# A change to a kernel

A Trainium2 kernel in raw Bass for eight cores. Each change is traced through the code before it is run; then its result is given, and at the end why.

## The inputs

From the reference program:

~~~python
kernel_name = 'mk_sandwich_d2_jaxref_1024_8b6366'
~~~

The reference program's inputs, by name, type and shape, before any split over the cores:

~~~text
L0_attn_x: float32 [8, 2048, 1024]
L0_attn_wq: float32 [1024, 1024]
L0_attn_bq: float32 [1024]
L0_attn_wk: float32 [1024, 1024]
L0_attn_bk: float32 [1024]
L0_attn_wv: float32 [1024, 1024]
L0_attn_bv: float32 [1024]
L0_attn_wo: float32 [1024, 1024]
L0_attn_bo: float32 [1024]
L0_ffn_Wqkv: float32 [6, 1024, 3072]
L0_ffn_q_scale: float32 [6, 64]
L0_ffn_k_scale: float32 [6, 64]
L0_ffn_Wo: float32 [6, 1024, 1024]
L0_ffn_ln_g: float32 [6, 1024]
L0_ffn_ln_b: float32 [6, 1024]
L0_ffn_W1: float32 [6, 1024, 5460]
L0_ffn_b1: float32 [6, 5460]
L0_ffn_W2: float32 [6, 2730, 1024]
L0_ffn_b2: float32 [6, 1024]
L1_attn_w_qkv: float32 [1024, 3072]
L1_attn_w_out: float32 [1024, 1024]
L1_attn_bandha_gate: float32 [16, 8]
L1_ffn_G1_R: float32 [1, 32, 4, 32]
L1_ffn_G2_R: float32 [4, 16, 1, 16]
L1_ffn_G1_I: float32 [1, 32, 4, 32]
L1_ffn_G2_I: float32 [4, 16, 1, 16]
L1_ffn_bias_real: float32 [512]
L1_ffn_bias_imag: float32 [512]
~~~

## The kernel

This version passes the check below. Parts that the changes do not touch are left out, as marked.

~~~python
import numpy as np
import concourse.bass as bass
import concourse.mybir as mybir
from concourse.bass_utils import run_bass_kernel_spmd
AF = mybir.ActivationFunctionType
OP = mybir.AluOpType
AX = mybir.AxisListType
F32 = mybir.dt.float32
BF16 = mybir.dt.bfloat16
N = 2048
D = 1024
NCH = 8
# ... lines 13 to 19 left out
class Tally:
# ... lines 21 to 24 left out
    def up(self, sem, key, by=1):
        self.count[sem] = self.count.get(sem, 0) + by
        self.new[key] = self.count[sem]
    def now(self, sem):
        return self.count.get(sem, 0)
    def at(self, *key):
        if self.table is None:
            return 1
        return self.table[key]
# ... lines 34 to 81 left out
def host_b3_inputs(inp):
# ... lines 83 to 86 left out
    def build_AB(G1, G2):
        A = np.zeros((4, 512, 512), f)
        B = np.zeros((4, 512, 512), f)
        for c in range(4):
            G1c = G1[0, :, c, :]
            G2c = G2[c, :, 0, :]
            for g in range(16):
                A[c, np.arange(32)[:, None] * 16 + g, np.arange(32)[None, :] * 16 + g] = G1c
            for b in range(32):
                B[c, b * 16 + np.arange(16)[:, None], b * 16 + np.arange(16)[None, :]] = G2c.T
        return np.ascontiguousarray(A), np.ascontiguousarray(B)
# ... lines 98 to 138 left out
    kk, mm = w.shape[-2:]
# ... lines 140 to 144 left out
def place(nc, table):
    k = Kern()
    k.nc = nc
    k.T = Tally(table)
# ... lines 149 to 155 left out
    def at(name, shape, dt, off):
        assert off + size(shape, dt) <= k.limit, name
        return nc.alloc_sbuf_tensor_at(name, shape, dt, offset=off)
# ... lines 159 to 208 left out
    k.lnhx = [xh(k, 0, 0, 1024), k.lnx[:, 0:1024]]
# ... lines 210 to 278 left out
    k.mm = nc.alloc_semaphore("mm")
# ... lines 280 to 313 left out
def xf(k, c, shifted, a, b):
    base = c * CW + 1 - (1 if shifted and c >= 4 else 0)
    return k.xT[:, base + a: base + b]
# ... lines 317 to 328 left out
def ln_act(k, e, tag, kind):
    T = k.T
    bf = kind in ("pre", "postx")
    for c in range(NCH):
        if c:
            e.wait_ge(k.mm, T.at(tag, "stat", c - 1, NIT - 1))
        if bf:
            src = xf(k, c, False, 0, N)
            T.up("act", (tag, "xs", c), 1)
            e.activation(k.lnx[:, :], src, AF.Copy).then_inc(k.act, 1)
        else:
            src = k.subout[:, c * N:(c + 1) * N]
        T.up("act", (tag, "sq", c))
        e.activation(k.lnq[:, :], src, AF.Square).then_inc(k.act, 1)
    immc = k.C["immc"]
    for it in range(NIT):
        e.wait_ge(k.mm, T.at(tag, "stat", NCH - 1, it))
# ... lines 346 to 355 left out
def ln_pe(k, e, tag, kind):
    T = k.T
    for c in range(NCH):
        e.wait_ge(k.act, T.at(tag, "sq", c))
        for it in range(NIT):
# ... lines 361 to 363 left out
            T.up("mm", (tag, "stat", c, it))
# ... lines 365 to 374 left out
def ln_dve(k, e, tag, kind, out_xT=False, gate=None):
    T = k.T
# ... lines 377 to 387 left out
    for i, (c, it) in enumerate(ln_order(kind)):
        tb = k.ln_tmp[i % 2]
        s0, s1 = it * 512, it * 512 + 512
        if kind == "post":
            src = k.subout[:, c * N + s0:c * N + s1]
        else:
            src = xf(k, c, False, s0, s1)
        if i == 0:
            e.wait_ge(k.mm, T.at(tag, "rM", NIT - 1))
        else:
            e.wait_ge(k.dve, T.now("dve"))
        T.up("dve", (tag, "scale", c, it))
        e.tensor_tensor(tb[:, :], src, half_bank(k, it), OP.mult).then_inc(k.dve, 1)
        e.wait_ge(k.dve, T.now("dve"))
        if kind == "pre":
# ... lines 403 to 405 left out
            if out_xT:
# ... lines 407 to 409 left out
                e.tensor_tensor(xf(k, c, False, s0, s1), tb[:, :], k.psm[it][:, :],
                                OP.subtract).then_inc(k.dve, 1)
        else:
# ... lines 413 to 415 left out
            e.wait_ge(k.dve, T.now("dve"))
            T.up("dve", (tag, "out", i))
            e.tensor_tensor(xf(k, c, False, s0, s1), tb[:, :], k.xo[i % 2][:, :], OP.add).then_inc(k.dve, 1)
def ln_sp(k, e, tag, kind, resid, scratch):
    T = k.T
    src = resid.rearrange("(c p) n -> p c n", p=128)
    for i, (c, it) in enumerate(ln_order(kind)):
# ... lines 423 to 427 left out
        e.dma_start(out=k.xo[i % 2][:, :], in_=src[:, c, it * 512:(it + 1) * 512]).then_inc(
            (k.xo0_in, k.xo1_in)[i % 2], 16)
def outproj_pool(k, e, tag, wo, strips_free, first, last):
    T = k.T
# ... lines 432 to 440 left out
    T = k.T
# ... lines 442 to 468 left out
def outproj_act(k, e, tag, bias):
    T = k.T
    for ec in range(8):
        if bias:
            e.wait_ge(k.dve, T.at(tag, "bo", ec))
        for it in range(NIT):
# ... lines 475 to 479 left out
            else:
                e.activation(dst, bank(k, obank(ec, it)), AF.Copy).then_inc(k.act, 1)
def outproj_dve_bias(k, e, tag):
    T = k.T
# ... lines 484 to 488 left out
    T = k.T
# ... lines 490 to 501 left out
def project_pe(k, e, tag, ln):
    T = k.T
    for n in range(64):
# ... lines 505 to 509 left out
        elif n > 7:
# ... lines 511 to 519 left out
    for n in range(32):
# ... lines 521 to 525 left out
        elif n < 8:
            e.wait_ge(k.act, T.at(tag, "ke", 56 + n))
        elif n % 2:
# ... lines 529 to 536 left out
def project_act(k, e, tag, biased):
    T = k.T
    for c in range(NCH):
        for it in range(NIT):
# ... lines 541 to 546 left out
            else:
                e.activation(dst, bank(k, n % 8), AF.Copy).then_inc(k.act, 1)
    for n in range(0, 32, 2):
# ... lines 550 to 552 left out
        e.activation(k.va[:, sc * 1024 + nh * 512:sc * 1024 + (nh + 1) * 512], bank(k, n % 8),
                     AF.Copy).then_inc(k.act, 1)
def project_dve(k, e, tag, biased):
    T = k.T
# ... lines 557 to 585 left out
    T = k.T
# ... lines 587 to 596 left out
    T = k.T
    _, h, hf = slots[i]
# ... lines 599 to 610 left out
    T = k.T
    _, h, n = slots[i]
    p, jc, hf = i % 2, n // 2, n % 2
# ... lines 614 to 622 left out
    T = k.T
# ... lines 624 to 640 left out
    T = k.T
# ... lines 642 to 656 left out
def b0_act(k, e):
    T = k.T
# ... lines 659 to 684 left out
    e.wait_ge(k.act, T.now("act"))
    ln_act(k, e, "b0ln2", "post")
def b0_rsum_act(k, e, h, it):
    T = k.T
# ... lines 689 to 692 left out
    elif h:
# ... lines 694 to 702 left out
    T = k.T
# ... lines 704 to 713 left out
    T = k.T
# ... lines 715 to 723 left out
    T = k.T
# ... lines 725 to 734 left out
    T = k.T
# ... lines 736 to 743 left out
    T = k.T
# ... lines 745 to 758 left out
    T = k.T
# ... lines 760 to 770 left out
def b0_dve(k, e):
    T = k.T
# ... lines 773 to 787 left out
    e.wait_ge(k.dve, T.now("dve"))
# ... lines 789 to 797 left out
    for h in range(H):
        for g in range(4):
# ... lines 800 to 806 left out
            elif g == 1 and h + 1 < H:
                b0_aug_copy_dve(k, e, h + 1)
            elif g == 3 and h + 1 < H:
# ... lines 810 to 816 left out
    e.wait_ge(k.dve, T.now("dve"))
    ln_dve(k, e, "b0ln2", "post")
def b0_pool(k, e):
    T = k.T
# ... lines 821 to 834 left out
    T = k.T
# ... lines 836 to 845 left out
    T = k.T
# ... lines 847 to 850 left out
def pieces(u, hf, t):
    if u == "A":
        out = [(-2, 0, 128, 0), (0, 0, 384, 128)]
    elif u == "B":
# ... lines 855 to 862 left out
def b1_tables_sp(k, e, l):
    T = k.T
# ... lines 865 to 868 left out
    for hf in range(2):
        if hf:
            e.wait_ge(k.dve, T.at("b1", "qk", l, 0, 7, 3))
        elif l:
# ... lines 873 to 877 left out
    T = k.T
# ... lines 879 to 887 left out
def wv_pool(k, e, l, hf, nh):
    T = k.T
    if hf:
        e.wait_ge(k.mm, T.at("b1", "wo", l, 0, 15))
    elif l:
        e.wait_ge(k.act, T.at("lnh", "gain", l - 1, 1, 15))
# ... lines 894 to 898 left out
def sq_pool(k, e, l, hf, c, g):
    T = k.T
# ... lines 901 to 905 left out
    elif g < 2:
# ... lines 907 to 912 left out
def b1_attn_pool(k, e, l):
    T = k.T
    for hf in range(2):
# ... lines 916 to 920 left out
        for c in range(NCH):
# ... lines 922 to 925 left out
            elif hf == 0:
# ... lines 927 to 937 left out
def proj_pe(k, e, l, hf, c, g):
    T = k.T
# ... lines 940 to 943 left out
    elif hf:
        e.wait_ge(k.dve, T.at("b1", "wor", l, 0, 15))
    elif l:
# ... lines 947 to 956 left out
def n2_pe(k, e, l, hf, c, g):
    T = k.T
    e.wait_ge(k.pool, T.at("b1", "sq", l, hf, c, g))
    if g == 0:
        if c:
            e.wait_ge(k.dve, T.at("b1", "t2", l, hf, c - 1, 3))
        elif hf:
            e.wait_ge(k.dve, T.at("b1", "wor", l, 0, 14))
        elif l:
            e.wait_ge(k.dve, T.at("b1", "w2r", l - 1, 1, 7, 0))
    T.up("mm", ("b1", "n2", l, hf, c, g))
    e.matmul(bank(k, 6)[32 * g:32 * g + 32, :], k.C["nsel"][:, :], k.sq[g % 2][:, :],
             start=True, stop=True).then_inc(k.mm, 1)
def rep_pe(k, e, l, hf, c, g):
    T = k.T
    e.wait_ge(k.act, T.at("b1", "rf", l, hf, c))
    if g:
        e.wait_ge(k.dve, T.at("b1", "t2", l, hf, c, g - 1))
    T.up("mm", ("b1", "rep", l, hf, c, g))
    e.matmul(bank(k, 6), k.C["nrep"][32 * g:32 * g + 32, :], k.rf[32 * g:32 * g + 32, :],
             start=True, stop=True).then_inc(k.mm, 1)
def swap_pe(k, e, l, hf, c, g):
    T = k.T
    e.wait_ge(k.dve, T.at("b1", "t0", l, hf, c, g))
    T.up("mm", ("b1", "swap", l, hf, c, g))
    e.matmul(bank(k, 6), k.C["swap"][:, :], k.t0[g % 2][:, :], start=True, stop=True).then_inc(k.mm, 1)
def vbanks(hf):
    return 4 if hf else 6
def v_pe(k, e, l, hf, n):
    T = k.T
    nh, sc = n // 8, n % 8
    if sc == 0:
        e.wait_ge((k.wv0_in, k.wv1_in)[nh], T.at("b1", "wv", l, hf if nh else 0, nh))
    nb = vbanks(hf)
    if n >= nb:
        e.wait_ge(k.act, T.at("b1", "v", l, hf, n - nb))
    elif hf:
        e.wait_ge(k.dve, T.at("b1", "wor", l, 0, 8 + n))
    elif l:
        e.wait_ge(k.dve, T.at("b1", "w2r", l - 1, 1, 4 + n // 2, n % 2))
    a = hf * 1024 + sc * 128
    for kc in range(NCH):
        i = e.matmul(bank(k, n % nb), xh(k, kc, a, a + 128, True), k.wv[nh][:, kc * 512:(kc + 1) * 512],
                     start=(kc == 0), stop=(kc == NCH - 1))
    T.up("mm", ("b1", "vmm", l, hf, n))
    i.then_inc(k.mm, 1)
def scores_pe(k, e, l, hf, c, t, u):
    T = k.T
    n = unit(c, t, u)
    if n == 0:
        e.wait_ge(k.act, T.at("b1", "v", l, hf, 15))
    elif n > 1:
        e.wait_ge(k.act, T.at("b1", "exp", l, hf, n - 2))
    if u == "A":
        e.wait_ge(k.dve, T.at("b1", "qk", l, hf, c, 2 * t + 1))
    for j, q0, w, o in pieces(u, hf, t):
        for par in range(2):
            r = slice(par * 64, par * 64 + 64)
            kk = 4 * t + j
            key = k.ktail[r, c * 256 + 256 + kk * 128:c * 256 + 384 + kk * 128] if kk < 0 else \
                k.kq[c % 2][r, kk * 128:(kk + 1) * 128]
            q = c * 1024 + t * 512 + q0
            i = e.matmul(bank(k, 2 * (n % 2) + par)[:, o:o + w], key, k.qo[r, q:q + w], start=True, stop=True)
    T.up("mm", ("b1", "st", l, hf, n))
    i.then_inc(k.mm, 1)
def pv_pe(k, e, l, hf, c, t, u):
    T = k.T
    n = unit(c, t, u)
    e.wait_ge(k.dve, T.at("b1", "mask", l, hf, n))
    if u == "A" and c + t == 0 and hf:
        e.wait_ge(k.dve, T.at("lnh", "mr", l, 0, 1))
    if u == "A" and c + t:
        e.wait_ge(k.dve, T.at("b1", "fo", l, hf, c - (t == 0), 1 - t))
    ps = pieces(u, hf, t)
    for i, (j, q0, w, o) in enumerate(ps):
        slot = (hf * 8 + 4 * t + j) % 10
        for out, ones in ((4, False), (5, True)):
            for par in range(2):
                h = 2 * c + par
                lhs = k.C["ones64"][:, :] if ones else k.vt[:, slot * 1024 + h * 64:slot * 1024 + (h + 1) * 64]
                i_ = e.matmul(bank(k, out)[par * 64:par * 64 + 64, q0:q0 + w], lhs,
                              k.E3[n % 3][:, par * 512 + o:par * 512 + o + w],
                              start=(u == "A" and i == 0), stop=(u == "C" and i == len(ps) - 1),
# ... lines 1040 to 1059 stand in the diff
        b = bank(k, 4 + 2 * hf + i)
        e.matmul(b, k.C["statA"][:, :], k.lnhx[hf][:, i * 512:i * 512 + 512], start=(c == 0), stop=False)
        m = e.matmul(b, k.C["statB"][:, :], k.lnhq[hf][:, i * 512:i * 512 + 512], start=False, stop=(c == 7))
    T.up("mm", ("lnh", "stat", l, hf, c))
    m.then_inc(k.mm, 1)
def lnh_chain_act(k, e, l, hf):
    T = k.T
    immc = k.C["immc"]
    e.wait_ge(k.mm, T.at("lnh", "stat", l, hf, 7))
    for i in range(2):
        T.up("act", ("lnh", "msq", l, hf, i))
        e.activation(k.f12[hf][i][0:64, :], bank(k, 4 + 2 * hf + i)[0:64, :], AF.Square,
                     scale=immc[0:64, 2:3]).then_inc(k.act, 1)
    for i in range(2):
        e.wait_ge(k.dve, T.at("lnh", "var", l, hf, i))
        T.up("act", ("lnh", "lnv", l, hf, i))
        e.activation(k.f12[hf][i][0:64, :], k.f12[hf][i][64:128, :], AF.Ln, bias=immc[0:64, 0:1]).then_inc(k.act, 1)
        e.wait_ge(k.act, T.at("lnh", "lnv", l, hf, i))
        T.up("act", ("lnh", "rstd", l, hf, i))
        e.activation(k.f12[hf][i][64:128, :], k.f12[hf][i][0:64, :], AF.Exp, scale=immc[0:64, 1:2]).then_inc(k.act, 1)
def lnh_chain_dve(k, e, l, hf):
    T = k.T
    for i in range(2):
        f, b = k.f12[hf][i], bank(k, 4 + 2 * hf + i)
        e.wait_ge(k.act, T.at("lnh", "msq", l, hf, i))
        T.up("dve", ("lnh", "var", l, hf, i))
        e.scalar_tensor_tensor(f[64:128, :], b[64:128, :], 1.0 / D, f[0:64, :], OP.mult, OP.subtract).then_inc(k.dve, 1)
    for i in range(2):
        f, b = k.f12[hf][i], bank(k, 4 + 2 * hf + i)
        e.wait_ge(k.act, T.at("lnh", "rstd", l, hf, i))
        T.up("dve", ("lnh", "mr", l, hf, i))
        e.scalar_tensor_tensor(f[0:64, :], b[0:64, :], 1.0 / D, f[64:128, :], OP.mult, OP.mult).then_inc(k.dve, 1)
def lnh_banks(k, hf, i):
    b = 6 if hf or i else 4
    return bank(k, b), bank(k, b + 1)
def lnh_rep_pe(k, e, l, hf, i):
    T = k.T
    f = k.f12[hf][i]
    rr, mm = lnh_banks(k, hf, i)
    e.wait_ge(k.dve, T.at("lnh", "mr", l, hf, 1))
    if hf == 0 and i:
        e.wait_ge(k.dve, T.at("b1", "t2", l, 1, 7, 3))
        e.wait_ge(k.act, T.at("b1", "raw", l, 1, 7, 3))
    elif hf == 0:
        e.wait_ge(k.dve, T.at("b1", "fo", l, 1, 7, 1))
    elif i:
        e.wait_ge(k.dve, T.at("lnh", "sub", l, 1, 0, 7))
    e.matmul(rr, k.C["rep64f"][64:128, :], f[64:128, :], start=True, stop=True)
    T.up("mm", ("lnh", "rep", l, hf, i))
    e.matmul(mm, k.C["rep64f"][0:64, :], f[0:64, :], start=True, stop=True).then_inc(k.mm, 1)
def lnh_apply_dve(k, e, l, hf, i, c):
    T = k.T
    n = c + 8 * (i if hf else 1 - i)
    tb = k.gb[hf][n % 4]
    rr, mm = lnh_banks(k, hf, i)
    a = hf * 1024 + i * 512
    if n > 3:
        e.wait_ge(k.act, T.at("lnh", "gain", l, hf, n - 4))
    if c == 0:
        e.wait_ge(k.mm, T.at("lnh", "rep", l, hf, i))
    T.up("dve", ("lnh", "mul", l, hf, i, c))
    e.tensor_tensor(tb[:, :], xf(k, c, True, a, a + 512), rr, OP.mult).then_inc(k.dve, 1)
    e.wait_ge(k.dve, T.at("lnh", "mul", l, hf, i, c))
    T.up("dve", ("lnh", "sub", l, hf, i, c))
    e.tensor_tensor(tb[:, :], tb[:, :], mm, OP.subtract).then_inc(k.dve, 1)
def lnh_gain_act(k, e, l, hf, i, c):
    T = k.T
    n = c + 8 * (i if hf else 1 - i)
    a = hf * 1024 + i * 512
    w = l * NCH + c
    e.wait_ge(k.dve, T.at("lnh", "sub", l, hf, i, c))
    T.up("act", ("lnh", "gain", l, hf, n))
    e.activation(xh(k, c, a, a + 512), k.gb[hf][n % 4][:, :], AF.Identity,
                 bias=k.st["lnb"][:, w:w + 1], scale=k.st["lng"][:, w:w + 1]).then_inc(k.act, 1)
def b1_attn_pe(k, e, l):
    T = k.T
    for hf in range(2):
        for g in range(4):
            proj_pe(k, e, l, hf, 0, g)
            v_pe(k, e, l, hf, g)
        v_pe(k, e, l, hf, 4)
        v_pe(k, e, l, hf, 5)
        if l == 0 and hf == 0:
            e.wait_ge(k.const_in, T.at("const"))
        for g in range(4):
            n2_pe(k, e, l, hf, 0, g)
        v_pe(k, e, l, hf, 6)
# ... lines 1147 to 1153 stand in the diff
            swap_pe(k, e, l, hf, 0, g)
# ... lines 1155 to 1173 stand in the diff
            scores_pe(k, e, l, hf, c, 0, "C")
            if rot:
                rep_pe(k, e, l, hf, c + 1, 0)
            pv_pe(k, e, l, hf, c, 0, "B")
            scores_pe(k, e, l, hf, c, 1, "A")
            if pro:
                proj_pe(k, e, l, hf, c + 2, 1)
            if rot:
                swap_pe(k, e, l, hf, c + 1, 0)
            pv_pe(k, e, l, hf, c, 0, "C")
            if rot:
                rep_pe(k, e, l, hf, c + 1, 1)
            scores_pe(k, e, l, hf, c, 1, "B")
            if pro:
                proj_pe(k, e, l, hf, c + 2, 2)
            if rot:
                swap_pe(k, e, l, hf, c + 1, 1)
            pv_pe(k, e, l, hf, c, 1, "A")
            scores_pe(k, e, l, hf, c, 1, "C")
            if rot:
                rep_pe(k, e, l, hf, c + 1, 2)
            if pro:
                proj_pe(k, e, l, hf, c + 2, 3)
            if rot:
                swap_pe(k, e, l, hf, c + 1, 2)
            pv_pe(k, e, l, hf, c, 1, "B")
            if rot:
                rep_pe(k, e, l, hf, c + 1, 3)
            pv_pe(k, e, l, hf, c, 1, "C")
            if rot:
                swap_pe(k, e, l, hf, c + 1, 3)
        if hf:
            lnh_rep_pe(k, e, l, 0, 0)
        nb = 4 if hf else 8
        for j in range(16):
            ec, t = j // 2, j % 2
            if t == 0:
                e.wait_ge((k.wo0_in, k.wo1_in, k.wo2_in, k.wo3_in)[ec % 4], T.at("b1", "woin", l, hf, ec))
            if j >= nb:
                e.wait_ge(k.dve, T.at("b1", "wor", l, hf, j - nb))
            for dc in range(NCH):
                if j < 2 and dc == 7:
                    e.wait_ge(k.dve, T.at("b1", "fo", l, hf, 7, t))
                i = e.matmul(bank(k, j % nb), k.wo4[ec % 4][:, dc * 128:(dc + 1) * 128],
                             k.qo[:, dc * 1024 + t * 512:dc * 1024 + (t + 1) * 512],
                             start=(dc == 0), stop=(dc == NCH - 1))
            T.up("mm", ("b1", "wo", l, hf, j))
            i.then_inc(k.mm, 1)
def raw_act(k, e, l, hf, c, g):
    T = k.T
    e.wait_ge(k.mm, T.at("b1", "proj", l, hf, c, g))
    if c > 1:
        e.wait_ge(k.dve, T.at("b1", "t0", l, hf, c - 2, g))
        e.wait_ge(k.pool, T.at("b1", "sq", l, hf, c - 2, g))
    elif hf or l:
        pl, ph = (l, 0) if hf else (l - 1, 1)
        e.wait_ge(k.dve, T.at("b1", "t0", pl, ph, 6 + c, g))
    T.up("act", ("b1", "raw", l, hf, c, g))
    e.activation(k.raw[c % 2 * 4 + g][:, :], bank(k, 7), AF.Copy).then_inc(k.act, 1)
def v_act(k, e, l, hf, n):
    T = k.T
    nh, sc = n // 8, n % 8
    slot = (hf * 8 + sc) % 10
    e.wait_ge(k.mm, T.at("b1", "vmm", l, hf, n))
    T.up("act", ("b1", "v", l, hf, n))
    e.activation(k.vt[:, slot * 1024 + nh * 512:slot * 1024 + (nh + 1) * 512], bank(k, n % vbanks(hf)),
                 AF.Copy).then_inc(k.act, 1)
def rf_act(k, e, l, hf, c):
    T = k.T
    e.wait_ge(k.dve, T.at("b1", "n2m", l, hf, c))
    T.up("act", ("b1", "lnn", l, hf, c))
    e.activation(k.n2m[:, :], k.n2m[:, :], AF.Ln).then_inc(k.act, 1)
    e.wait_ge(k.act, T.at("b1", "lnn", l, hf, c))
    if c:
        e.wait_ge(k.mm, T.at("b1", "rep", l, hf, c - 1, 3))
    T.up("act", ("b1", "rf", l, hf, c))
    e.activation(k.rf[:, :], k.n2m[:, :], AF.Exp, scale=k.C["immc"][:, 1:2]).then_inc(k.act, 1)
def exp_act(k, e, l, hf, c, t, u):
    T = k.T
    n = unit(c, t, u)
    o = used(u, hf, t)
    e.wait_ge(k.mm, T.at("b1", "st", l, hf, n))
    if n > 2:
        e.wait_ge(k.mm, T.at("b1", "pv", l, hf, n - 3))
    T.up("act", ("b1", "exp", l, hf, n))
    e.activation(k.E3[n % 3][:, :].rearrange("p (a q) -> p a q", a=2)[:, :, o:512],
                 k.pbig[n % 2][:, :].rearrange("p (a q) -> p a q", a=2)[:, :, o:512], AF.Exp).then_inc(k.act, 1)
def rsum_act(k, e, l, hf, c, t):
    T = k.T
    e.wait_ge(k.mm, T.at("b1", "pv", l, hf, unit(c, t, "C")))
    if c + t:
        e.wait_ge(k.dve, T.at("b1", "fo", l, hf, c - (t == 0), 1 - t))
    T.up("act", ("b1", "lns", l, hf, c, t))
    e.activation(k.rs[:, :], bank(k, 5), AF.Ln).then_inc(k.act, 1)
    e.wait_ge(k.act, T.at("b1", "lns", l, hf, c, t))
    T.up("act", ("b1", "rs", l, hf, c, t))
    e.activation(k.rs[:, :], k.rs[:, :], AF.Exp, scale=k.C["immc"][:, 6:7]).then_inc(k.act, 1)
def b1_attn_act(k, e, l):
    for hf in range(2):
        for g in range(4):
            raw_act(k, e, l, hf, 0, g)
            v_act(k, e, l, hf, g)
        v_act(k, e, l, hf, 4)
        v_act(k, e, l, hf, 5)
        rf_act(k, e, l, hf, 0)
# ... lines 1279 to 1295 stand in the diff
            if rot:
                rf_act(k, e, l, hf, c + 1)
            exp_act(k, e, l, hf, c, 0, "A")
            exp_act(k, e, l, hf, c, 0, "B")
            if pro:
                raw_act(k, e, l, hf, c + 2, 0)
            exp_act(k, e, l, hf, c, 0, "C")
            exp_act(k, e, l, hf, c, 1, "A")
            if pro:
                raw_act(k, e, l, hf, c + 2, 1)
            rsum_act(k, e, l, hf, c, 0)
            exp_act(k, e, l, hf, c, 1, "B")
            if pro:
                raw_act(k, e, l, hf, c + 2, 2)
# ... lines 1310 to 1321 stand in the diff
def n2m_dve(k, e, l, hf, c):
    T = k.T
    e.wait_ge(k.mm, T.at("b1", "n2", l, hf, c, 3))
    if c:
        e.wait_ge(k.act, T.at("b1", "rf", l, hf, c - 1))
    T.up("dve", ("b1", "n2m", l, hf, c))
    e.tensor_scalar_max(k.n2m[:, :], bank(k, 6), 1e-24).then_inc(k.dve, 1)
def mask_dve(k, e, l, hf, c, t, u):
    T = k.T
    n = unit(c, t, u)
    o = used(u, hf, t)
    a, b = (max(o, 128), 384) if u == "C" else (o, 512)
    E = k.E3[n % 3][:, :].rearrange("p (a q) -> p a q", a=2)[:, :, a:b]
    m = k.P1["m" + u][:, a:b].unsqueeze(1).to_broadcast([128, 2, b - a])
    e.wait_ge(k.act, T.at("b1", "exp", l, hf, n))
    T.up("dve", ("b1", "mask", l, hf, n))
    e.tensor_tensor(E, E, m, OP.mult).then_inc(k.dve, 1)
def t0_dve(k, e, l, hf, c, g):
    T = k.T
    scol = k.st["qsc" if g % 2 == 0 else "ksc"][:, l:l + 1]
    e.wait_ge(k.mm, T.at("b1", "rep", l, hf, c, g))
    T.up("dve", ("b1", "t0", l, hf, c, g))
    e.scalar_tensor_tensor(k.t0[g % 2][:, :], k.raw[c % 2 * 4 + g][:, :], scol, bank(k, 6),
                           OP.mult, OP.mult).then_inc(k.dve, 1)
def t1_dve(k, e, l, hf, c, g):
    T = k.T
    A = k.rt["rtAq" if g % 2 == 0 else "rtAk"][:, g // 2 * 512:(g // 2 + 1) * 512]
    if c == 0 and g == 0:
        e.wait_ge(k.tab_in, T.at("b1", "tab", l, hf))
    e.wait_ge(k.dve, T.at("b1", "t0", l, hf, c, g))
    T.up("dve", ("b1", "t1", l, hf, c, g))
    e.tensor_tensor(k.t1[:, :], k.t0[g % 2][:, :], A, OP.mult).then_inc(k.dve, 1)
def rot_dve(k, e, l, hf, c, g):
    T = k.T
    t = g // 2
    B = k.rt["rtBq" if g % 2 == 0 else "rtBk"][:, t * 512:(t + 1) * 512]
    e.wait_ge(k.mm, T.at("b1", "swap", l, hf, c, g))
    T.up("dve", ("b1", "t2", l, hf, c, g))
    e.tensor_tensor(k.t2[:, :], bank(k, 6), B, OP.mult).then_inc(k.dve, 1)
    if g % 2 == 0:
        out = k.qo[:, c * 1024 + t * 512:c * 1024 + (t + 1) * 512]
        if c == 0 and t == 0 and (hf or l):
            pl, ph = (l, 0) if hf else (l - 1, 1)
            e.wait_ge(k.mm, T.at("b1", "wo", pl, ph, 15))
    else:
        out = k.kq[c % 2][:, t * 512:(t + 1) * 512]
    e.wait_ge(k.dve, T.at("b1", "t2", l, hf, c, g))
    if g == 3 and hf == 0:
        e.tensor_tensor(k.ktail[:, c * 256:(c + 1) * 256], k.t1[:, 256:512], k.t2[:, 256:512],
                        OP.add).then_inc(k.dve, 1)
        T.up("dve", ("b1", "kt", l, hf, c, g))
    T.up("dve", ("b1", "qk", l, hf, c, g))
    e.tensor_tensor(out, k.t1[:, :], k.t2[:, :], OP.add).then_inc(k.dve, 1)
def fo_dve(k, e, l, hf, c, t):
    T = k.T
    e.wait_ge(k.act, T.at("b1", "rs", l, hf, c, t))
    T.up("dve", ("b1", "fo", l, hf, c, t))
    e.tensor_tensor(k.qo[:, c * 1024 + t * 512:c * 1024 + (t + 1) * 512], bank(k, 4), k.rs[:, :],
                    OP.mult).then_inc(k.dve, 1)
def b1_attn_dve(k, e, l):
# ... lines 1382 to 1392 stand in the diff
            if rot:
                n2m_dve(k, e, l, hf, c + 1)
            mask_dve(k, e, l, hf, c, 0, "A")
            mask_dve(k, e, l, hf, c, 0, "B")
            if rot:
                t0_dve(k, e, l, hf, c + 1, 0)
                t1_dve(k, e, l, hf, c + 1, 0)
            mask_dve(k, e, l, hf, c, 0, "C")
# ... lines 1401 to 1406 stand in the diff
            fo_dve(k, e, l, hf, c, 0)
# ... lines 1408 to 1413 stand in the diff
            mask_dve(k, e, l, hf, c, 1, "C")
            if rot:
                rot_dve(k, e, l, hf, c + 1, 2)
                t0_dve(k, e, l, hf, c + 1, 3)
# ... lines 1418 to 1433 stand in the diff
            T.up("dve", ("b1", "wor", l, hf, j))
            e.tensor_tensor(x, x, bank(k, j % nb), OP.add).then_inc(k.dve, 1)
def b1_ffn_pool(k, e, l):
    T = k.T
    for hf in range(2):
        for mc in range(NMC):
            n = hf * NMC + mc
            if n > 2:
                e.wait_ge(k.mm, T.at("b1", "ag", l, (n - 3) // NMC, (n - 3) % NMC, 1))
            elif mc == 0:
                e.wait_ge(k.dve, T.at("b1", "qk", l, 1, 7, 3))
            elif mc == 2:
                e.wait_ge(k.mm, T.at("b1", "pv", l, 1, 47))
            T.up(f"w1s{n % 3}_in", ("b1", "w1", l, hf, mc), 16)
            e.dma_start(out=k.w1s[n % 3][:, :].rearrange("p (g kc m) -> p g kc m", g=2, m=128),
                        in_=k.W1p[l, mc]).then_inc((k.w1s0_in, k.w1s1_in, k.w1s2_in)[n % 3], 16)
            if mc == 5 or mc == 6:
                ec = mc - 5
                if hf:
                    e.wait_ge(k.mm, T.at("b1", "w2", l, 0, 6 + ec, 1))
                else:
                    e.wait_ge(k.act, T.at("lnh", "gain", l, 0, 15))
                T.up(f"w2s{ec}_in", ("b1", "w2in", l, hf, ec), 16)
                e.dma_start(out=k.w2s[ec][:, :].rearrange("p (kc m) -> p kc m", m=128),
                            in_=k.W2p[l, ec]).then_inc((k.w2s0_in, k.w2s1_in)[ec], 16)
        if hf and l + 1 < DEPTH:
            wv_pool(k, e, l + 1, 0, 0)
            wv_pool(k, e, l + 1, 0, 1)
            wqk_pool(k, e, l + 1, 0, 0)
            wqk_pool(k, e, l + 1, 0, 1)
        for ec in range(2, 8):
            e.wait_ge(k.mm, T.at("b1", "w2", l, hf, ec - 2, 1))
            T.up(f"w2s{ec % 2}_in", ("b1", "w2in", l, hf, ec), 16)
            e.dma_start(out=k.w2s[ec % 2][:, :].rearrange("p (kc m) -> p kc m", m=128),
                        in_=k.W2p[l, ec]).then_inc((k.w2s0_in, k.w2s1_in)[ec % 2], 16)
def b1_ffn_pe(k, e, l):
    T = k.T
    for hf in range(2):
        t0 = hf * 1024
        for n in range(2 * NMC):
            mc, it = n // 2, n % 2
            b = (hf * NMC + mc) % 3
            if it == 0:
                e.wait_ge((k.w1s0_in, k.w1s1_in, k.w1s2_in)[b], T.at("b1", "w1", l, hf, mc))
            np = 4 if hf else 3
            if n >= np:
                e.wait_ge(k.dve, T.at("b1", "m", l, hf, n - np))
            elif hf and n < 2:
                e.wait_ge(k.dve, T.at("b1", "w2r", l, 0, 6 + n, 1))
                e.wait_ge(k.act, T.at("lnh", "gain", l, 1, 15))
            elif n == 0:
                e.wait_ge(k.act, T.at("lnh", "gain", l, 0, 15))
                e.wait_ge(k.dve, T.at("b1", "wor", l, 1, 15))
            for g in range(2):
                for kc in range(NCH):
                    o = g * 1024 + kc * 128
                    i = e.matmul(bank(k, 2 * (n % np) + g), k.w1s[b][:, o:o + 128],
                                 xh(k, kc, t0 + it * 512, t0 + it * 512 + 512),
                                 start=(kc == 0), stop=(kc == NCH - 1))
            T.up("mm", ("b1", "ag", l, hf, mc, it))
            i.then_inc(k.mm, 1)
            if hf == 0 and n % 2 and 3 <= n < 19:
                lnh_stat_pe(k, e, l, 1, n // 2 - 1)
        for ec in range(8):
            e.wait_ge((k.w2s0_in, k.w2s1_in)[ec % 2], T.at("b1", "w2in", l, hf, ec))
            for it in range(2):
                j = ec * 2 + it
                nb = 8 if hf else 6
                if j >= nb:
                    e.wait_ge(k.dve, T.at("b1", "w2r", l, hf, (j - nb) // 2, it))
                elif hf:
                    e.wait_ge(k.dve, T.at("b1", "m", l, hf, 40 + j // 2))
                else:
                    e.wait_ge(k.dve, T.at("b1", "m", l, hf, (42, 43, 41)[j // 2]))
                if hf == 0 and j % 8 == 0:
                    lnh_rep_pe(k, e, l, 1, j // 8)
                for kc in range(NMC):
                    if ec == 0 and kc == NMC - 1:
                        e.wait_ge(k.dve, T.at("b1", "m", l, hf, 42 + it))
                    i = e.matmul(bank(k, j % nb), k.w2s[ec % 2][:, kc * 128:(kc + 1) * 128],
                                 k.Mst[:, kc * 1024 + it * 512:kc * 1024 + (it + 1) * 512],
                                 start=(kc == 0), stop=(kc == NMC - 1))
                T.up("mm", ("b1", "w2", l, hf, ec, it))
                i.then_inc(k.mm, 1)
def b1_ffn_act(k, e, l):
    T = k.T
    for hf in range(2):
        for n in range(2 * NMC):
            mc, it = n // 2, n % 2
            e.wait_ge(k.mm, T.at("b1", "ag", l, hf, mc, it))
            if n > 3:
                e.wait_ge(k.dve, T.at("b1", "m", l, hf, n - 4))
            elif hf:
                e.wait_ge(k.dve, T.at("b1", "m", l, 0, 40 + n))
            T.up("act", ("b1", "gel", l, hf, n))
# ... lines 1529 to 1535 stand in the diff
                c = n // 4
                e.wait_ge(k.dve, T.at("b1", "w2r", l, 0, c, 1))
                T.up("act", ("b1", "xb", l, 0, c))
                e.activation(xh(k, c, 0, 1024), xf(k, c, False, 0, 1024), AF.Copy).then_inc(k.act, 1)
        for n in range(0 if hf else 16):
            lnh_gain_act(k, e, l, 1, n // 8, n % 8)
    if l + 1 < DEPTH:
        for c in range(NCH):
            e.wait_ge(k.dve, T.at("b1", "w2r", l, 1, c, 1))
            T.up("act", ("b1", "xb", l, 1, c))
            e.activation(xh(k, c, 1024, N), xf(k, c, False, 1024, N), AF.Copy).then_inc(k.act, 1)
def b1_ffn_dve(k, e, l):
    T = k.T
    for hf in range(2):
        t0 = hf * 1024
        for n in range(2 * NMC):
            mc, it = n // 2, n % 2
            e.wait_ge(k.act, T.at("b1", "gel", l, hf, n))
            if n == 0 and hf:
                e.wait_ge(k.mm, T.at("b1", "w2", l, 0, 7, 1))
            T.up("dve", ("b1", "m", l, hf, n))
            e.scalar_tensor_tensor(k.Mst[:, mc * 1024 + it * 512:mc * 1024 + (it + 1) * 512],
# ... lines 1558 to 1564 stand in the diff
                if hf == 0:
                    lnh_apply_dve(k, e, l, 1, ec // 4, (2 * ec + it) % 8)
                e.wait_ge(k.mm, T.at("b1", "w2", l, hf, ec, it))
                x = xf(k, ec, False, t0 + it * 512, t0 + it * 512 + 512)
                T.up("dve", ("b1", "w2r", l, hf, ec, it))
                e.scalar_tensor_tensor(x, bank(k, (ec * 2 + it) % (8 if hf else 6)),
                                       k.st["b2s"][:, l * NCH + ec:l * NCH + ec + 1], x,
                                       OP.add, OP.add).then_inc(k.dve, 1)
def b1_pe(k, e):
    ln_pe(k, e, "b1ln1", "pre")
    for l in range(DEPTH):
        b1_attn_pe(k, e, l)
        b1_ffn_pe(k, e, l)
    ln_pe(k, e, "b1ln2", "postx")
def b1_act(k, e):
    T = k.T
    e.wait_ge(k.dve, T.at("b1", "x0z"))
    ln_act(k, e, "b1ln1", "pre")
    for l in range(DEPTH):
        b1_attn_act(k, e, l)
        b1_ffn_act(k, e, l)
    e.wait_ge(k.dve, T.at("b1", "w2r", 5, 1, 7, 1))
    ln_act(k, e, "b1ln2", "postx")
def b1_dve(k, e):
    T = k.T
    e.wait_ge(k.dve, T.now("dve"))
    e.memset(k.xT[:, :].rearrange("p (c w) -> p c w", w=CW)[:, :, 0:1], 0.0).then_inc(k.dve, 1)
    T.up("dve", ("b1", "x0z"))
    ln_dve(k, e, "b1ln1", "pre", out_xT=True, gate=("spill", 0))
    e.wait_ge(k.dve, T.now("dve"))
    for l in range(DEPTH):
        b1_attn_dve(k, e, l)
        b1_ffn_dve(k, e, l)
        e.wait_ge(k.dve, T.now("dve"))
    ln_dve(k, e, "b1ln2", "postx")
def b1_pool(k, e):
    for l in range(DEPTH):
        b1_attn_pool(k, e, l)
        b1_ffn_pool(k, e, l)
def b2_units():
    return [(c, it, j) for c in range(NCH) for it in range(NIT) for j in range(4 * it + 4)]
def b2_from(it, j):
    return max(0, 128 * (j - 4 * it))
def b2_pool(k, e):
    T = k.T
    for c in range(NCH):
        if c > 1:
            e.wait_ge(k.act, T.at("b2", "gate", c - 2))
        else:
            e.wait_ge(k.mm, T.at("b1", "w2", 5, 1, 7, 1))
        T.up(f"gl{c % 2}_in", ("b2", "glog", c), 16)
        e.dma_start(out=k.glog[c % 2][:, :], in_=k.glogd[c]).then_inc((k.gl0_in, k.gl1_in)[c % 2], 16)
    project_pool(k, e, "b2", k.w2qk, k.w2v, "b2ln1")
    outproj_pool(k, e, "b2", k.wout2, (k.mm, T.at("b2", "qk", 63)), 0, 8)
def b2_scores_pe(k, e, n):
    T = k.T
    c, it, j = b2_units()[n]
    o = b2_from(it, j)
    if n < 2:
        e.wait_ge(k.act, T.at("b2", "ve", 30))
        e.wait_ge(k.dve, T.at("b2", "ve", 31))
    else:
        e.wait_ge(k.act, T.at("b2", "exp", n - 2))
    for par in range(2):
        r = slice(par * 64, par * 64 + 64)
        i = e.matmul(k.pbig[n % 2][:, par * 512 + o:par * 512 + 512],
                     k.subout[r, c * N + j * 128:c * N + (j + 1) * 128],
                     k.OT[r, c * N + it * 512 + o:c * N + (it + 1) * 512], start=True, stop=True)
    T.up("mm", ("b2", "st", n))
    i.then_inc(k.mm, 1)
def b2_pv_pe(k, e, n):
    T = k.T
    c, it, j = b2_units()[n]
    o = b2_from(it, j)
    p = it % 2
    if j >= 4 * it:
        e.wait_ge(k.dve, T.at("b2", "mask", n))
    else:
        e.wait_ge(k.act, T.at("b2", "exp", n))
    if j == 0 and 4 * c + it > 1:
# ... lines 1645 to 1655 left out
    T = k.T
# ... lines 1657 to 1667 left out
    T = k.T
# ... lines 1669 to 1672 left out
def b2_act(k, e):
    T = k.T
# ... lines 1675 to 1688 left out
    e.wait_ge(k.act, T.now("act"))
    ln_act(k, e, "b2ln2", "post")
def b2_dve(k, e):
    T = k.T
    e.wait_ge(k.dve, T.now("dve"))
# ... lines 1694 to 1712 left out
    e.wait_ge(k.dve, T.now("dve"))
    ln_dve(k, e, "b2ln2", "post")
def b2_finish_dve(k, e, c, it, last):
    T = k.T
    p = it % 2
    e.wait_ge(k.mm, T.at("b2", "pv", last))
    e.wait_ge(k.dve, T.now("dve"))
# ... lines 1720 to 1725 left out
def b3_pool(k, e):
    T = k.T
    for hf, (A, B) in enumerate((("AR", "BR"), ("AI", "BI"))):
        for cc in range(4):
# ... lines 1730 to 1733 left out
            elif n == 0:
                e.wait_ge(k.dve, T.at("b2ln2", "out", 31))
            T.up(f"a3{b}_in", ("b3", "a", n), 16)
            e.dma_start(out=k.a3[b][:, :].rearrange("p (kc m) -> p kc m", m=512),
                        in_=k.G3[A][cc].rearrange("(kc p) m -> p kc m", p=128)).then_inc((k.a30_in, k.a31_in)[b], 16)
            T.up(f"b3{b}_in", ("b3", "b", n), 16)
            e.dma_start(out=k.b3[b][:, :].rearrange("p (kc m) -> p kc m", m=512),
                        in_=k.G3[B][cc].rearrange("(kc p) m -> p kc m", p=128)).then_inc((k.b30_in, k.b31_in)[b], 16)
def b3_terms(k, hf):
    return ((k.wr, 0), (k.wineg, 4)) if hf == 0 else ((k.wi, 0), (k.wr, 4))
def b3_pe(k, e):
    T = k.T
    for hf in range(2):
# ... lines 1747 to 1760 left out
    for hf in range(2):
        for oc in range(4):
            for it in range(NIT):
# ... lines 1764 to 1766 left out
                elif it == 0:
# ... lines 1768 to 1777 left out
def b3_act(k, e):
    T = k.T
    for hf, dst in ((0, k.wr), (1, k.wi)):
        for mc in range(4):
            e.wait_ge(k.mm, T.at("b3", "w", hf * 4 + 3, mc))
            T.up("act", ("b3", "wr" if hf == 0 else "wi", mc))
            e.activation(dst[:, mc * 512:(mc + 1) * 512], k.psm[mc][:, :], AF.Copy).then_inc(k.act, 1)
# ... lines 1785 to 1789 left out
    e.wait_ge(k.act, T.now("act"))
# ... lines 1791 to 1799 left out
    e.wait_ge(k.act, T.now("act"))
    ln_act(k, e, "b3ln2", "post")
def b3_dve(k, e):
    T = k.T
    e.wait_ge(k.dve, T.now("dve"))
# ... lines 1805 to 1827 left out
    T = k.T
# ... lines 1829 to 1903 left out
~~~

## The check

Each version is built for the chip and then run in the instruction-level simulator with its race detector on. The run must end, and the outputs must be finite and agree with the reference within bounds. A version can fail by a data race, a semaphore race, a deadlock, NaN or inf, wrong values, a read of memory that it has not written, or a refusal by the build. The simulator fills memory that was never written with NaN and refuses most reads of bytes that still belong to an earlier tile.

## Change 1, to the kernel above

~~~diff
--- before.py
+++ after.py
@@ -1040,20 +1040,27 @@
                               skip_group_check=True)
     T.up("mm", ("b1", "pv", l, hf, n))
     i_.then_inc(k.mm, 1)
-def lnh_cast_act(k, e, l, hf, c):
+def lnh_cast_dve(k, e, l, hf, c):
+    T = k.T
+    if c:
+        e.wait_ge(k.mm, T.at("lnh", "stat", l, hf, c - 1))
+    else:
+        e.wait_ge(k.dve, T.now("dve"))
+    T.up("dve", ("lnh", "xs", l, hf, c))
+    e.tensor_copy(k.lnhx[hf], xf(k, c, True, hf * 1024, hf * 1024 + 1024)).then_inc(k.dve, 1)
+def lnh_square_act(k, e, l, hf, c):
     T = k.T
     if c:
         e.wait_ge(k.mm, T.at("lnh", "stat", l, hf, c - 1))
     else:
         e.wait_ge(k.dve, T.at("b1", "wor", l, hf, 15))
     src = xf(k, c, True, hf * 1024, hf * 1024 + 1024)
-    e.activation(k.lnhx[hf], src, AF.Copy).then_inc(k.act, 1)
-    T.up("act", ("lnh", "xs", l, hf, c))
     e.activation(k.lnhq[hf], src, AF.Square).then_inc(k.act, 1)
     T.up("act", ("lnh", "sq", l, hf, c))
 def lnh_stat_pe(k, e, l, hf, c):
     T = k.T
     e.wait_ge(k.act, T.at("lnh", "sq", l, hf, c))
+    e.wait_ge(k.dve, T.at("lnh", "xs", l, hf, c))
     if c == 0 and hf:
         e.wait_ge(k.dve, T.at("lnh", "sub", l, 0, 1, 7))
     for i in range(2):
@@ -1147,7 +1154,6 @@
         v_pe(k, e, l, hf, 7)
         if hf:
             lnh_stat_pe(k, e, l, 0, 0)
-            lnh_stat_pe(k, e, l, 0, 1)
         for g in range(4):
             rep_pe(k, e, l, hf, 0, g)
             v_pe(k, e, l, hf, 8 + 2 * g)
@@ -1155,19 +1161,20 @@
             proj_pe(k, e, l, hf, 1, g)
             v_pe(k, e, l, hf, 9 + 2 * g)
             if hf:
-                lnh_stat_pe(k, e, l, 0, 2 + g)
+                lnh_stat_pe(k, e, l, 0, 1 + g)
         if hf:
+            lnh_stat_pe(k, e, l, 0, 5)
             lnh_stat_pe(k, e, l, 0, 6)
             lnh_stat_pe(k, e, l, 0, 7)
         for c in range(NCH):
             rot, pro = c < 7, c < 6
             if hf and c == 7:
                 lnh_rep_pe(k, e, l, 0, 1)
+            scores_pe(k, e, l, hf, c, 0, "A")
+            scores_pe(k, e, l, hf, c, 0, "B")
             if rot:
                 for g in range(4):
                     n2_pe(k, e, l, hf, c + 1, g)
-            scores_pe(k, e, l, hf, c, 0, "A")
-            scores_pe(k, e, l, hf, c, 0, "B")
             if pro:
                 proj_pe(k, e, l, hf, c + 2, 0)
             pv_pe(k, e, l, hf, c, 0, "A")
@@ -1279,17 +1286,17 @@
         v_act(k, e, l, hf, 6)
         v_act(k, e, l, hf, 7)
         if hf:
-            lnh_cast_act(k, e, l, 0, 0)
-            lnh_cast_act(k, e, l, 0, 1)
+            lnh_square_act(k, e, l, 0, 0)
         for g in range(4):
             v_act(k, e, l, hf, 8 + 2 * g)
             raw_act(k, e, l, hf, 1, g)
             v_act(k, e, l, hf, 9 + 2 * g)
             if hf:
-                lnh_cast_act(k, e, l, 0, 2 + g)
+                lnh_square_act(k, e, l, 0, 1 + g)
         if hf:
-            lnh_cast_act(k, e, l, 0, 6)
-            lnh_cast_act(k, e, l, 0, 7)
+            lnh_square_act(k, e, l, 0, 5)
+            lnh_square_act(k, e, l, 0, 6)
+            lnh_square_act(k, e, l, 0, 7)
             lnh_chain_act(k, e, l, 0)
         for c in range(NCH):
             rot, pro = c < 7, c < 6
@@ -1310,12 +1317,9 @@
             exp_act(k, e, l, hf, c, 1, "C")
             if pro:
                 raw_act(k, e, l, hf, c + 2, 3)
-            if hf and c == 7:
-                for x in range(4):
-                    lnh_gain_act(k, e, l, 0, 1, x)
             rsum_act(k, e, l, hf, c, 1)
         if hf:
-            for x in range(4, 8):
+            for x in range(8):
                 lnh_gain_act(k, e, l, 0, 1, x)
             for x in range(NCH):
                 lnh_gain_act(k, e, l, 0, 0, x)
@@ -1382,11 +1386,17 @@
     T = k.T
     for hf in range(2):
         n2m_dve(k, e, l, hf, 0)
+        if hf:
+            lnh_cast_dve(k, e, l, 0, 0)
         for g in range(4):
             t0_dve(k, e, l, hf, 0, g)
             t1_dve(k, e, l, hf, 0, g)
+            if hf:
+                lnh_cast_dve(k, e, l, 0, 1 + g)
             rot_dve(k, e, l, hf, 0, g)
         if hf:
+            for x in range(5, 8):
+                lnh_cast_dve(k, e, l, 0, x)
             lnh_chain_dve(k, e, l, 0)
         for c in range(NCH):
             rot = c < 7
@@ -1401,6 +1411,8 @@
             if rot:
                 rot_dve(k, e, l, hf, c + 1, 0)
             mask_dve(k, e, l, hf, c, 1, "A")
+            if hf and c == 7:
+                lnh_apply_dve(k, e, l, 0, 1, 0)
             if rot:
                 t0_dve(k, e, l, hf, c + 1, 1)
                 t1_dve(k, e, l, hf, c + 1, 1)
@@ -1408,6 +1420,8 @@
             if rot:
                 rot_dve(k, e, l, hf, c + 1, 1)
             mask_dve(k, e, l, hf, c, 1, "B")
+            if hf and c == 7:
+                lnh_apply_dve(k, e, l, 0, 1, 1)
             if rot:
                 t0_dve(k, e, l, hf, c + 1, 2)
                 t1_dve(k, e, l, hf, c + 1, 2)
@@ -1418,16 +1432,14 @@
                 t1_dve(k, e, l, hf, c + 1, 3)
                 rot_dve(k, e, l, hf, c + 1, 3)
             if hf and c == 7:
-                for x in range(4):
-                    lnh_apply_dve(k, e, l, 0, 1, x)
+                lnh_apply_dve(k, e, l, 0, 1, 2)
             fo_dve(k, e, l, hf, c, 1)
-        if hf:
-            for x in range(4, 8):
-                lnh_apply_dve(k, e, l, 0, 1, x)
         nb = 4 if hf else 8
         for j in range(16):
-            if hf and j % 2 == 1:
-                lnh_apply_dve(k, e, l, 0, 0, j // 2)
+            if hf and j < 5:
+                lnh_apply_dve(k, e, l, 0, 1, 3 + j)
+            elif hf and 7 <= j < 15:
+                lnh_apply_dve(k, e, l, 0, 0, j - 7)
             e.wait_ge(k.mm, T.at("b1", "wo", l, hf, j))
             a = hf * 1024 + j % 2 * 512
             x = xf(k, j // 2, False, a, a + 512)
@@ -1529,7 +1541,7 @@
             e.activation(k.tg[n % 4][:, :], bank(k, 2 * (n % (4 if hf else 3)) + 1), AF.Gelu,
                          bias=k.st["b1gs"][:, l * NMC + mc:l * NMC + mc + 1]).then_inc(k.act, 1)
             if hf == 0 and n % 2 == 0 and n < 16:
-                lnh_cast_act(k, e, l, 1, n // 2)
+                lnh_square_act(k, e, l, 1, n // 2)
             elif hf == 0 and n == 43:
                 lnh_chain_act(k, e, l, 1)
             if hf and n % 4 == 3 and n < 32 and l + 1 < DEPTH:
@@ -1558,7 +1570,9 @@
                                    bank(k, 2 * (n % (4 if hf else 3))),
                                    k.st["b1as"][:, l * NMC + mc:l * NMC + mc + 1], k.tg[n % 4][:, :],
                                    OP.add, OP.mult).then_inc(k.dve, 1)
-            if hf == 0 and n == 43:
+            if hf == 0 and n % 2 == 0 and n < 16:
+                lnh_cast_dve(k, e, l, 1, n // 2)
+            elif hf == 0 and n == 43:
                 lnh_chain_dve(k, e, l, 1)
         for ec in range(8):
             for it in range(2):
~~~

### Trace

1. Hunks in order.
 - `lnh_cast_act` splits into `lnh_cast_dve` (copy into `k.lnhx[hf]`, key "xs" on `k.dve`) and `lnh_square_act` (`k.lnhq[hf]`, key "sq" on `k.act`). `lnh_stat_pe` gains a wait on "xs".
 - PE attention, hf=1: stats go from 0,1 / 2+g / 6,7 to 0 / 1+g / 5,6,7.
 - PE: `n2_pe(c+1)` (bank 6) moves behind scores A and B (banks 0 to 3).
 - ACT: squares follow the new stat order; gains 0..3 leave c=7 and follow the last `rsum_act`.
 - DVE attention: casts 0, 1+g, 5..7 added; applies (i=1) 0, 1, 2 spread through c=7; 3..7 at wor j=0..4; i=0 applies at j=7..14.
 - FFN: ACT squares and DVE casts at even n<16.

2. Operands. `e.tensor_copy(k.lnhx[hf], xf(...))` is a VectorE SBUF-to-SBUF copy of [128,1024]. `k.lnhx` holds `xh(k, 0, 0, 1024)` and `k.lnx[:, 0:1024]`, both already access patterns. The read and written ranges are those of the removed activation. The Trainium skill's pages list copy and cast for VectorE, so the operation is legal.

3. Does the first hf=0 cast overwrite bytes still in use? It follows `n2m_dve(1,0)` and waits on `T.now("dve")`, which includes wor(l,0,15). That wor waited on wo(l,0,15), which PE issues after all hf=0 projections and v matmuls that read xh's first half. The v matmuls of hf=1 start at column 1024, and chunk 0 is the unshifted chunk under the printed `xf` rule. The same wait makes the xT residual writes visible, which matters because VectorE queue order does not make a same-engine read-after-write safe. Both directions are covered.

4. Are cast, square and stat correctly chained? For c=3, DVE waits on stat 2 before overwriting `lnhx`, ACT waits on stat 2 before overwriting `lnhq`, and stat 3 waits on both "sq" 3 and "xs" 3. At c=0 stat writes banks 4 and 5, last read by hf=0 wor; "xs" 0 follows wor 15, so these banks are free. For hf=1 the banks are 6 and 7, whose last readers are the i=1 applies; `T.at("lnh", "sub", l, 0, 1, 7)` is still awaited, and that apply now runs at j=4. Each wait has its producer.

5. Does the new interleaving deadlock in hf=1 attention?
 - PE runs n2(0), v6, v7, stat 0, rep 0, v8, swap 0, proj, v9, stat 1, rep 1, and so on.
 - DVE runs n2m, cast 0, t0(0), t1, cast 1, rot 0, t0(1).
 - Stat 0 needs cast 0 and square 0, neither of which needs rep 0. Cast 1 needs stat 0, already issued. Swap 0 needs t0(0), before cast 1. Stat 1 needs cast 1. Rep 1 needs t2(0), from rot 0, which needs swap 0.
 - Middle g=2: cast 3 waits on stat 2, which PE issued at the end of g=1.
 - Last g=3: cast 4 and stat 4. Then cast 5 waits on stat 4, cast 6 on stat 5, cast 7 on stat 6.
 - ACT: square 1 stands after v9 and waits on stat 0; square 4 stands after v15 and waits on stat 3; squares 5..7 follow. `lnh_chain_act` then waits on stat 7, and the DVE chain on msq.
 No cycle appears in these trips.

6. Did scores A or B rely on the n2 wait that used to precede them? `n2_pe` waits on t2(c,3). `scores_pe` for A waits on qk(c,1) for t=0, which follows qk(c,0) on DVE, so query and key are covered. Later t=1 scores wait on qk(c,3). Banks: scores n waits on exp n-2, and n=1 follows the n=0 wait on v 15. The moved n2 still waits on its pool sq and on t2(c,3), the last reader of bank 6. At c=0, scores 0 and 1 need only v and qk. At c=3, scores 18 and 19 need exp 16 and 17, which ACT issues in c=2, before the rf(4) that needs n2(4). At c=7 no n2 is issued. The move adds no wait back onto n2m or rf; the left-out branches of `sq_pool` cannot be checked, but n2's own sq wait remains.

7. Are the early applies at c=7 safe? PE issues `lnh_rep_pe(l,0,1)` before scores 42; it needs t2(7,3) and raw(7,3), both done in earlier iterations. Apply 0 follows mask 45 and waits on that rep, then reads banks 6 and 7, which nothing else uses at c=7 because rot and pro are false. Applies 0..3 have n=0..3 and distinct gb slots, so no gain is needed within this round. Whether `gb` shares bytes with something live until scores 47 depends on left-out allocation lines; no printed line shows such an overlap.

8. Does moving the gains stall DVE? Gain 0 is issued after `rsum_act(7,1)`. DVE runs fo(7,1), then apply 3 at j=0, then apply 4 at j=1, waiting on gain 0. rsum(7,1) needs pv 47 and fo(7,0), both independent of apply 4. Numbering: j=0..4 gives x=3..7; j=7..14 gives x=0..7 for i=0, with n=8..15. Apply n=8 waits on gain 4 and on rep(0,0), which PE issues before wo after fo(7,1). Banks 4 and 5 stand apart from hf=1 wo's banks 0..3. The half-0 reads end at column 1023 or 1022, while wor writes from 1024, so reordering them against wor changes no value.

9. Does the FFN interleave deadlock?
 - n=0: m0, then cast 0, whose `now` includes wor(1,15) and m0.
 - n=2: cast 1 waits on stat 0, issued after ag 3, which needs m0 only.
 - n=8: cast 4 waits on stat 3, after ag 9, which needs m6.
 - n=14: cast 7 waits on stat 6, after ag 15, needing m12; stat 7 follows ag 17, needing m14, which precedes cast 7.
 ACT's square at n=2c waits on the same stat, and its gel waits on m(n-4). All needed m's precede the waiting cast. Overwriting `lnx` in the next layer is ordered behind stat 7 by the chain's msq and var waits.

10. Weighing: every traced wait has an earlier producer, the buffers and banks have their guards, and no arithmetic changes except the engine doing the bf16 copy. The riskiest new access is the DVE write into `xh` chunk 0; `e.wait_ge(k.dve, T.now("dve"))` closes it. The remaining doubt is the unseen placement of `gb`. The forecast is a pass.

Verdict before the run: it passes the check (chance of passing: 86 in 100).

### Result

The version passed the check. It also gave the right result on a Trainium2 chip.

## Why change 1 passed

A near version deadlocked:

~~~text
DeadlockException: Deadlock detected!
simulate(): machine quiescent with 5 timeline(s) still parked — deadlock:
  Core 0: PE waits for DVE, DVE waits for PE.
  Core 0: PE is stuck at I-8925 (EventSemaphore, just before kernel.py:1068): dve (Sem102) is 1326 and must be >= 1329. DVE I-57378 (TensorScalarPtr, kernel.py:1348) would add 1, but comes 1 instruction after I-57377, where DVE is stuck; 4357 more instructions would add to it.
[cut]
~~~

From that version to this one:

~~~diff
--- before.py
+++ after.py
@@ -1155,5 +1155,4 @@
         if hf:
             lnh_stat_pe(k, e, l, 0, 0)
-            lnh_stat_pe(k, e, l, 0, 1)
         for g in range(4):
             rep_pe(k, e, l, hf, 0, g)
@@ -1163,6 +1162,7 @@
             v_pe(k, e, l, hf, 9 + 2 * g)
             if hf:
-                lnh_stat_pe(k, e, l, 0, 2 + g)
+                lnh_stat_pe(k, e, l, 0, 1 + g)
         if hf:
+            lnh_stat_pe(k, e, l, 0, 5)
             lnh_stat_pe(k, e, l, 0, 6)
             lnh_stat_pe(k, e, l, 0, 7)
@@ -1288,5 +1288,4 @@
         if hf:
             lnh_square_act(k, e, l, 0, 0)
-            lnh_square_act(k, e, l, 0, 1)
         for g in range(4):
             v_act(k, e, l, hf, 8 + 2 * g)
@@ -1294,6 +1293,7 @@
             v_act(k, e, l, hf, 9 + 2 * g)
             if hf:
-                lnh_square_act(k, e, l, 0, 2 + g)
+                lnh_square_act(k, e, l, 0, 1 + g)
         if hf:
+            lnh_square_act(k, e, l, 0, 5)
             lnh_square_act(k, e, l, 0, 6)
             lnh_square_act(k, e, l, 0, 7)
~~~

The place most able to break is the start of the hf=1 half. `lnh_cast_dve(k, e, l, 0, 1 + g)` stands after `t0_dve` and `t1_dve`, and `t0_dve` waits on "rep". Both queues run in order, so PE must issue `rep_pe(k, e, l, hf, 0, 0)` before any stat that needs cast 1. The line `lnh_stat_pe(k, e, l, 0, 1 + g)`, placed after the rep, swap and proj of trip g, does so: before the loop PE runs only stat 0, whose cast 0 precedes `t0_dve`.

The near version kept `lnh_stat_pe(k, e, l, 0, 1)` ahead of the loop. Its message has PE waiting for dve 1329 at 1326, with DVE stuck one instruction before a TensorScalarPtr at line 1348, which by the hunk offsets is `t0_dve`'s `scalar_tensor_tensor`, behind its wait on "rep". The gap of 3 fits t0, t1 and cast 1. PE then waits for cast 1, DVE for rep 0, which PE has not reached.

In the kernel before the change, the same early stat 1 was safe: `lnh_cast_act` ran on ACT, where cast 1 waited only on stat 0. The rule (a wait's producer must not stand behind something the waiter has yet to issue) comes from the code's queue order; the message shows its breach. Whether the PE move alone would suffice, without the two ACT hunks, is not run.

The trace in hindsight. Step 5 decided it: its list for PE, "stat 0, rep 0, v8, swap 0, proj, v9, stat 1", is the very order that the near version broke, by putting stat 1 ahead of rep 0; "Stat 1 needs cast 1" is why that order matters. Step 10 names the `xh` chunk 0 write as the riskiest access, while the near run points at the order of step 5. Steps 3, 6 and 7 leaned on left-out lines (`xh`, `sq_pool`, the `gb` allocation). The pass shows no fault from them in the simulator, and the chip run gave the right result; neither shows where `gb` lies.

To carry over. When a producer moves to another engine's in-order queue, list what now stands ahead of it there, and check that the consumer's engine issues whatever those instructions wait for before it waits on the producer.
